# A change to a kernel

A Trainium2 kernel in raw Bass. Each change is traced through the code before it is run; then its result is given, and at the end why.

## The inputs

From the reference program:

~~~python
kernel_name = 'mk_early_fusion_d2_tok_img768_r4_3fa488'
~~~

The reference program's inputs, by name, type and shape:

~~~text
x: float32 [16, 1, 224, 224]
txt: float32 [16, 128, 192]
L0_tok_W: float32 [192, 256]
L0_attn_W_A: float32 [192, 12]
L0_attn_W_V: float32 [192, 192]
L0_attn_W_proj: float32 [192, 192]
L0_attn_b_proj: float32 [192]
L0_ffn_in_weight: float32 [768, 192]
L0_ffn_in_bias: float32 [768]
L0_ffn_out_weight: float32 [768, 192]
L1_attn_sc_token: float32 [1, 196, 192]
L1_attn_W_qkv: float32 [192, 576]
L1_attn_W_proj: float32 [192, 192]
L1_attn_b_proj: float32 [192]
L1_ffn_w_router: float32 [4, 192]
L1_ffn_gamma1: float32 [192]
L1_ffn_beta1: float32 [192]
L1_ffn_w1: float32 [1344, 192]
L1_ffn_b1: float32 [1344]
L1_ffn_w2: float32 [384, 960]
L1_ffn_b2: float32 [384]
~~~

## The kernel

This version passes the check below. Parts that the changes do not touch are left out, as marked.

~~~python
import numpy as np
import concourse.bass as bass
from concourse import mybir
from contextlib import ExitStack
B = 16
IMG, TXT, SC = 196, 128, 196
N = IMG + TXT
C = 192
P, T = 108, 3
KC = 96
KP = 128
H, D = 12, 16
NK1 = N + SC
TK1, KT1 = P, 5
LAST1 = NK1 - (KT1 - 1) * TK1
TK2, KT2 = P, T
FH = 768
FT = FH // 128
E, CAP = 4, N // 2
SCK = (128, C - 128)
PAD = 8 * ((CAP + 7) // 8) - CAP
ROUNDS = (CAP + PAD) // 8
NF = N // 2 + 1
FW = 82
SCALE = float(D) ** -0.5
Q_PARTS = (0, 0, 0, 1, 1, 2)
K_PARTS = (0, 1, 2, 0, 1, 0)
GROUPS = 3
NP = 12
EPS4, EPS5 = 1e-5, 1e-6
ORDER_1 = (
    "den ln2_1 m m m spread0 a s s v_0.0",
    "m s m s m p s v_0.1 s ln2_3 recip m m v_1.0 s s t2_0 a pack2 s",
    "s a m s t2_1 s m m m s shared hid0 hid1",
    "m m hid2 p hid3 hid4 hid5 norm m s m a s",
    "m spread1 proj4_0.0 proj4_0.1 m proj4_1 s out_0.0 ln4_0 s out_0.1 out_0.2 ln4_1 s out_0.3 ln4_2 a s s r",
    "m out_1.0 p m m m out_1.1 ln4_3 m a t4_0 ln3_0 t4_1 m s m s tok.0",
    "ln3_1 m s tok.1 m m s t5_0 ln3_3 hab m s a",
    "hc t5_1 log s exp m m t3_0 t3_1 m prob hx s s m m qk0 m ln1_0 s qk1 s qk2 m s s a s ln1_1 todram s prt s s s p",
    "r a s",
    "a s s t1_0 t1_1 ln1_3",
    "a",
    "s zv s val_0.0 val_0.1 zs p s val_1 m s m s zt m m m s dft_0.0 m p s m dft_0.1 m m s m dft_1.0 m m m s dft_1.1 m a",
    "of pack0 s s a m s s m",
    "m s a s inv_0.0 m s",
    "s pack1 inv_0.1 s inv_1.0 inv_1.1 r a p s proj_0.0 xload proj_0.1 proj_1 ln2_0 s",
)
OFF_1 = {"den": -1, "recip": -1, "spread": -1, "norm": -1, "proj4": -1, "ln4": -1, "hx": -1, "t4": -1, "t5": -1,
         "log": -1, "exp": -1, "prob": -1, "prt": -1, "v": 0, "pack2": 0, "hab": 0,
         "t2": 1, "hid": 1, "out": 1, "hc": 1, "ln3": 1, "t3": 1, "qk": 1, "todram": 1, "pack0": 1, "pack1": 1,
         "tok": 2, "ln1": 2, "t1": 2, "zv": 2, "val": 2, "zs": 2, "zt": 2, "dft": 2, "of": 2, "inv": 2,
         "proj": 2, "ln2_0": 2, "ln2": 1, "xload": 3}
ORDER_2 = (
    "a m m m v_0.0 s m den m s m pack2 v_0.1 m m s scale0 v_1.0 m scale1",
    "spread0 s m s m m s s qk0 s spread1 s recip p p p qk1 r a s s todram qk2",
    "a s",
    "m m m s s m out_0.0 p yload p s m m m s a s s norm m m m out_0.1",
    "out_0.2 m s m out_0.3 s s pack0 a",
    "r out_1.0 s out_1.1 s s a",
    "fin_0.0 s s m a s s m p",
    "p fin_0.1 s s a m s s m fin_1.0 s m s m m s hold end p hid0 hid1 pack1 m m m s tload hid2 m m",
    "a p hid3 r hid4 hid5",
)
OFF_2 = {"den": -1, "recip": -1, "spread": -1, "norm": -1, "fin": -1, "end": -1, "v": 0, "out": 0, "pack2": 0,
         "tload": 0, "hold": -1, "yload": 2, "scale": 1, "qk": 1, "hid": 1, "todram": 1, "pack0": 1, "pack1": 1}
BY_DVE = ("zt", "inv", "proj", "out", "proj4", "log", "prt", "fin", "qk")
BY_ACT = ("tok", "t1", "zv", "val", "dft", "t2", "hid", "t3", "v", "t4", "t5")
def has(i, lo, hi):
    return not isinstance(i, int) or lo <= i <= hi
def stem(name):
    return name.rstrip("0123456789").rstrip("_") if name[:2] != "ln" else name[:3]
def number(name):
    tail = name[len(name.rstrip("0123456789")):]
    return int(tail) if tail else 0
def base(step):
    return step if step in BY_DVE + BY_ACT else stem(step)
class Signal:
    def __init__(self, sem, per, primed=1, first=0):
        self.sem, self.per, self.primed, self.first, self.passed = sem, per, primed, first, 0
    def at(self, i, n):
        return (i + self.primed) * self.per + n
class Ring:
    def __init__(self, name, banks, uses, signal, first):
        self.banks, self.nb, self.side, self.shared = banks, banks.shape[1], 0, ()
        self.start = {use: u for u, (use, _) in enumerate(uses)}
        self.uses = [who for _, who in uses]
        self.full = signal(name + "_full", len(uses), first=first)
        self.free = {e: signal(f"{name}_free_{e}", self.uses.count(e), first=first) for e in sorted(set(self.uses))}
    def passed(self, n):
        self.full.passed = n
        for e, s in self.free.items():
            s.passed = self.uses[:n].count(e)
    def skip(self, eng, who, i, use):
        u = self.start[use]
        if who == "pe":
            for v in range(u - self.nb, u):
                self.emptied_at(eng, i if v >= 0 else i - 1, v % len(self.uses))
            eng.wait_ge(self.full.sem, self.full.at(i, u))
            eng.sem_inc(self.full.sem, 1)
        elif self.uses[u] == who:
            s = self.free[who]
            eng.wait_ge(s.sem, s.at(i, self.uses[:u].count(who)))
            eng.sem_inc(s.sem, 1)
    def emptied_at(self, eng, i, u):
        s = self.free[self.uses[u]]
        eng.wait_ge(s.sem, s.at(i, self.uses[:u + 1].count(self.uses[u])))
    def filled(self, eng, i, use):
        eng.wait_ge(self.full.sem, self.full.at(i, self.start[use] + 1))
    def emptied(self, eng, i, use):
        self.emptied_at(eng, i, self.start[use])
    def bank(self, eng, i, use):
        u = self.start[use]
        if self.sharing(i):
            self.emptied_at(eng, i if u else i - 1, u - 1 if u else len(self.uses) - 1)
            return self.banks[:, self.side, :]
        if u >= self.nb:
            self.emptied_at(eng, i, u - self.nb)
        else:
            p = len(self.uses) - 1
            while p % self.nb != u % self.nb:
                p -= 1
            self.emptied_at(eng, i - 1, p)
        return self.banks[:, u % self.nb, :]
    def at(self, i, use):
        return self.banks[:, self.side if self.sharing(i) else self.start[use] % self.nb, :]
    def sharing(self, i):
        return isinstance(i, int) and i in self.shared
# ... lines 128 to 130 left out
class Attention:
    def __init__(self, name, kt, rows, halves, values, order, offsets, lin, mps, signal, first):
        self.kt, self.rows, self.halves, self.values, self.offsets = kt, rows, halves, values, offsets
        self.mu = 4 * T if halves == 1 else 6 * T
        self.units = H * kt
        self.tile = [min(rows, (N if halves == 1 else NK1) - k * rows) for k in range(kt)]
# ... lines 137 to 139 left out
        for slot, words in enumerate(order):
            q = (slot // kt + 1) % GROUPS
            if slot % kt == 0:
                m = 0
            for word in words.split():
                step, _, part = word.partition(".")
                offset = offsets.get(step, offsets.get(base(step)))
                if self.begin is None and offset is not None and has(first + offset, 0, B - 1):
# ... lines 148 to 151 left out
                elif word == "a":
                    self.items.append(("a", (slot - 1) % (GROUPS * kt), 0))
# ... lines 154 to 178 left out
        self.summed = signal(name + "_summed", self.units)
# ... lines 180 to 190 left out
        self.scr_in = signal(name + "_scr_in", 128)
        self.pack_in = [signal(f"{name}_pack_in{q}", 64) for q in range(GROUPS)]
    def live(self, item, i):
# ... lines 194 to 198 left out
        return has({"s": i, "a": i - (what == GROUPS * self.kt - 1)}.get(kind, i + (what == 0 or kind == "m" and what[0] == 0)), 0, B - 1)
    def batch(self, i, q):
        return i if q else i + 1
def build(nc, A):
# ... lines 203 to 205 left out
    with ctx:
# ... lines 207 to 260 left out
        of = sb("of", [KP, 2, 2, C])
# ... lines 262 to 267 left out
        kpack = sb("kpack", [KP, H, NK1], bf16)
# ... lines 269 to 311 left out
        scr_k = dram("scr_k", (3, C, N), bf16)
# ... lines 313 to 318 left out
        one = Attention("own_shared", KT1, TK1, 2, v1, ORDER_1, OFF_1, lin, mps, signal, -2)
# ... lines 320 to 327 left out
        def item(eng, who, i, att, quad, sums, maxima, rows, step, entry):
# ... lines 329 to 332 left out
            elif kind == "a":
                j = i - 1 if what == GROUPS * att.kt - 1 else i
# ... lines 335 to 346 left out
            elif kind == "p":
                if isinstance(i, int) and i in PICKED[att is two]:
# ... lines 349 to 363 left out
        def woven(i):
            def held(entry):
# ... lines 366 to 368 left out
                return kind == "a" and what == two.kt - 1 and not any(x[1] == "proj4_1" for x in passed)
# ... lines 370 to 379 left out
        def turn(eng, run_one, run_two, start=None):
            for i in (B - 1, B):
                if start:
                    start()
                for att, entry in woven(i):
                    if att is one:
# ... lines 386 to 408 left out
        def comes_first(att, j):
            return att is two and isinstance(j, int) and j == 0
# ... lines 411 to 432 left out
        picks_in = signal("picks_in", 0)
        picked = signal("picked", 0)
        picks_out = signal("picks_out", 0)
        pick_sums = signal("pick_sums", 0)
        pick_step = signal("pick_step", 0)
        moe_in = signal("moe_in", 96)
        tail_in = signal("tail_in", 32)
        yT_ready = signal("yT_ready", 2)
        fin_ready = signal("fin_ready")
        stored = signal("stored", 16)
        held = signal("held")
        dve_link = signal("dve_link", 0)
        gate_pe, gate_pool, gate_sp = signal("gate_pe", 0), signal("gate_pool", 0), signal("gate_sp", 0)
        MEMSETS_POOL, SETUP_POOL, SETUP_DVE = 13, 17, 9
        block = ctx.enter_context(nc.Block())
        TOKENS = [(w_tok, A["w_tok"]), (ident, A["ident"])]
        FIRST = [(w_a, A["w_a"]), (w_v0, A["w_v0"]), (dft, A["dft"]),
                 (idft, A["idft"]), (w_p0, A["w_p0"])]
        LOADS = [
            (w_in, A["w_in"]), (b_in, A["b_in"]), (w_qkv, A["w_qkv"]), (w_out, A["w_out"]),
            (w_r, A["w_r"]), (gamma, A["gamma"]), (beta, A["beta"]), (w_p1, A["w_p1"]), (w_1, A["w_1"]),
            (cum, A["cum"]), (cum8, A["cum8"])]
        HALF = B * E // 2
        NFIRST, NLOAD = len(FIRST), len(LOADS) + 6
        w_2s = prob[:, 0:6, 0:C]
        w_2as = prob[:, 6:9, 0:C]
        def tiles2(bank):
            return bank.rearrange("p (t c) -> p t c", t=2)[:, :, 0:C]
        @block.sync
        def _(sp):
            for dst, src in TOKENS:
                sp.dma_start(dst.ap(), src).then_inc(loads_tok.sem, 16)
            for dst, src in FIRST:
                sp.dma_start(dst.ap(), src).then_inc(loads_first.sem, 16)
            for dst, src in LOADS[:4]:
                sp.dma_start(dst.ap(), src).then_inc(loads.sem, 16)
            sp.dma_start(xS[0:KC, :, N:NK1], A["sc"]).then_inc(loads.sem, 16)
            for dst, src in LOADS[4:]:
                sp.dma_start(dst.ap(), src).then_inc(loads.sem, 16)
            sp.dma_start(w_2[:, :, :], A["w_2"][:, 0]).then_inc(loads.sem, 16)
            sp.dma_start(w_2s, A["w_2"][:, 1]).then_inc(loads.sem, 16)
            sp.dma_start(w_2a[:, :, :], A["w_2a"][0]).then_inc(loads.sem, 16)
            sp.dma_start(w_2as, A["w_2a"][1]).then_inc(loads.sem, 16)
            sp.dma_start(b_2[:, :, :], A["b_2"].partition_broadcast(P)).then_inc(loads.sem, 16)
            def shared_keys():
                sp.wait_ge(setup_pool.sem, MEMSETS_POOL)
                sp.wait_ge(sc_pieces.sem, 2)
                for m in range(2):
                    sp.dma_start(scr_k[:, 128 * m:128 * m + SCK[m], 0:SC].rearrange("s p n -> p s n"),
                                 piece[0:SCK[m], m, :, 0:SC]).then_inc(sc_scr.sem, 16)
                sp.wait_ge(sc_scr.sem, 32)
                for r, s in enumerate(K_PARTS):
                    sp.dma_start(kpack[r * D:(r + 1) * D, :, N:NK1],
                                 scr_k[s, :, 0:SC].rearrange("(d h) n -> d h n", d=D)).then_inc(sc_pack.sem, 16)
                sp.wait_ge(sc_pack.sem, 16 * 6)
            def to_dram(att, j):
                sp.wait_ge(att.pack_in[-1].sem, att.pack_in[-1].at(j - 1, 64))
                if comes_first(att, j):
                    sp.wait_ge(one.pack_in[-1].sem, one.pack_in[-1].at(B - 1, 64))
                def queries(m, p1, r, n):
                    sp.dma_start(scr_q[r:r + n, 128 * m:128 * m + p1, :].rearrange("s p n -> p s n"),
                                 piece[0:p1, m, Q_PARTS[r]:Q_PARTS[r] + 1, :].broadcast_to([p1, n, N])).then_inc(att.scr_in.sem, 16)
                def keys(m, p0, c0, c1):
                    sp.dma_start(scr_k[:, c0:c1, :].rearrange("s p n -> p s n"),
                                 piece[p0:128, m, :, :]).then_inc(att.scr_in.sem, 16)
                for m, p1 in ((0, 128), (1, 64)):
                    sp.wait_ge(att.first.sem, att.first.at(j, m + 1))
                    queries(m, p1, 0, 3)
                for m, p1 in ((0, 128), (1, 64)):
                    sp.wait_ge(att.third.sem, att.third.at(j, m + 1))
                    queries(m, p1, 3, 2)
                    queries(m, p1, 5, 1)
                keys(1, 64, 0, 64)
                sp.wait_ge(att.third.sem, att.third.at(j, 3))
                keys(2, 0, 64, C)
            def pack(att, j, q):
                sp.wait_ge(att.scr_in.sem, att.scr_in.at(j, 128))
                sp.sem_inc(gate_sp.sem)
                sp.wait_ge(att.exped.sem, att.exped.at(j - 1, 4 * att.kt * (q + 1)))
                if comes_first(att, j):
# ... lines 513 to 518 stand in the diff
                                 ).then_inc(att.pack_in[q].sem, 16)
            def denominators(att, name, k, j):
                if name == "den":
                    sp.wait_ge(att.copied.sem, att.copied.at(j, GROUPS))
                    sp.wait_ge(att.inverted.sem, att.inverted.at(j - 1, 1))
                    if comes_first(att, j):
                        sp.wait_ge(one.inverted.sem, one.inverted.at(B - 1, 1))
                    sp.dma_start(dsm[:, :], av[D:128:32, :, :]).then_inc(att.den_in.sem, 16)
                elif k == 0:
                    sp.wait_ge(att.inverted.sem, att.inverted.at(j, 1))
                    sp.wait_ge(att.bc_in.sem, att.bc_in.at(j - 1, 64))
                    if comes_first(att, j):
                        sp.wait_ge(one.bc_in.sem, one.bc_in.at(B - 1, 64))
                    sp.dma_start(rec_d.rearrange("h (c e) -> (h c) e", e=36), drec[:, :]).then_inc(att.rec_out.sem, 16)
                else:
                    sp.wait_ge(att.rec_out.sem, att.rec_out.at(j, 16))
                    sp.wait_ge(att.normed.sem, att.normed.at(j - 1, 1))
                    if comes_first(att, j):
                        sp.wait_ge(one.normed.sem, one.normed.at(B - 1, 1))
                    for hd in range(4):
                        n = 32 if hd == 0 and att is one else D
                        sp.dma_start(bc[32 * hd:32 * hd + n, :, :], rec_d[hd].partition_broadcast(n)).then_inc(att.bc_in.sem, 16)
            def first_step(name, k, c, what, j, i):
                if name == "shared":
                    shared_keys()
                elif name == "todram":
                    to_dram(one, j)
                elif name in ("den", "spread"):
                    denominators(one, name, k, j)
                elif name == "pack":
                    pack(one, j, k)
                elif name == "hc":
                    front.emptied(sp, i, "out_1")
                    sp.wait_ge(hab_ready.sem, hab_ready.at(j - 1, 16))
                    sp.dma_start(hc[:, :, :], h[:, :, :]).then_inc(hc_ready.sem, 16)
                elif name == "hab":
                    front.emptied(sp, i, "proj4_1")
                    sp.wait_ge(hc_ready.sem, hc_ready.at(j, 16))
                    sp.dma_start(hab[:, :, :], hc[:, :, :]).then_inc(hab_ready.sem, 16)
                elif name == "hx":
                    sp.wait_ge(hx_ready.sem, hx_ready.at(j, 1))
                    sp.dma_start(hx_d[j], hx[:, :, :]).then_inc(spilled.sem, 16)
                elif name == "prt":
                    front.emptied(sp, i, "prt")
                    sp.sem_inc(gate_sp.sem)
                    sp.dma_start(pr_d[bass.ds(j * E, E), :], prT[:, :]).then_inc(spilled.sem, 16)
                elif name == "t5" and k == 1:
                    front.emptied(sp, i, "t5_1")
                    sp.dma_start(y_d[j], yA[:, :, :]).then_inc(spilled.sem, 16)
            def counts(j):
                for k, a, b, e in ((0, 0, 24, 0), (0, 24, 48, 1), (0, 48, 96, 2), (1, 0, 96, 3), (1, 96, 97, 0)):
                    sp.dma_start(cntb[a:b, k, :], cnt_d[j, e].partition_broadcast(b - a)).then_inc(moe_in.sem, 16)
            def fetch_picks(k):
                sp.wait_ge(spilled.sem, spilled.at(B // 2 * (k + 1) - 1, 48))
                sp.dma_start(pall[HALF * k:HALF * (k + 1), :], pr_d[HALF * k:HALF * (k + 1), :]).then_inc(picks_in.sem, 16)
            def store_picks(k):
                sp.wait_ge(picked.sem, 4 * k + 3)
                sp.dma_start(cnt_d.rearrange("b e n -> (b e) n")[HALF * k:HALF * (k + 1), :],
                             cntall[HALF * k:HALF * (k + 1), :]).then_inc(picks_out.sem, 16)
                sp.wait_ge(picked.sem, 4 * k + 4)
                sp.dma_start(gm_d[:, :, B * 4 * k:B * 4 * (k + 1)], gmall[:, :, B * 4 * k:B * 4 * (k + 1)]).then_inc(picks_out.sem, 16)
                sp.wait_ge(picks_out.sem, 32 * (k + 1))
            def begin_second():
                store_picks(0)
                sp.dma_start(yB[:, :, :], y_d[0]).then_inc(moe_in.sem, 16)
                counts(0)
            def second_step(name, k, c, what, j, i):
                if name == "yload":
                    sp.wait_ge(yT_ready.sem, yT_ready.at(j - 1, 2))
                    sp.dma_start(yB[:, :, :], y_d[j]).then_inc(moe_in.sem, 16)
                    counts(j)
                elif name == "todram":
                    to_dram(two, j)
                elif name in ("den", "spread"):
                    denominators(two, name, k, j)
                elif name == "pack":
                    pack(two, j, k)
                elif name == "end":
                    sp.wait_ge(fin_ready.sem, fin_ready.at(j, 1))
                    sp.dma_start(A["out"][j].rearrange("(t p) c -> p t c", p=P), fin[:, :, :]).then_inc(stored.sem, 16)
# ... lines 599 to 610 left out
        def _(pool):
# ... lines 612 to 616 left out
            FEW = ((of[64:KP, :, :, :], 0.0), (aT[KC:KP, :, :], 0.0), (aT[KC:KC + 1, :, :], 1.0), (minus_half[:, :, :], -0.5))
            REST = ((xS[KC:KP, :, :], 0.0), (v1[:, :, :, :], 0.0), (kpack[KC:KP, :, :], 0.0), (yA[KC:KP, :, :], 0.0),
                    (v1[:, 0:KT1 - 1, :, D:D + 1], 1.0), (v1[0:LAST1, KT1 - 1, :, D:D + 1], 1.0),
                    (kpack[6 * D:6 * D + 3, :, :], 1.0), (yA[KC:KC + 1, :, :], 1.0), (bc[:, :, :], 1.0))
# ... lines 621 to 643 left out
            def parts(att, ring, j, i, m):
                ring.emptied(pool, i, f"qk{m}")
                pool.wait_ge(att.scr_in.sem, att.scr_in.at(j, 0))
                if comes_first(att, j):
                    pool.wait_ge(one.scr_in.sem, one.scr_in.at(B - 1, 128))
# ... lines 649 to 660 left out
                w = 2 if n == 3 else 1
                pool.wait_ge(vars_known[n].sem, vars_known[n].at(j, w))
                nc.gpsimd.tensor_tensor(root[n][:, 0:w, :], vars4[:, n, 0:w, :], minus_half[:, 0:w, :],
                                        ALU.pow).then_inc(root_known[n].sem, 1)
            def first_step(name, k, c, what, j, i):
                if name == "shared":
                    shared_pieces()
                    both_layers()
                elif name in ("ln1", "ln2", "ln3", "ln4"):
                    if k == 1:
                        reciprocal_roots(number(name) - 1, j)
                        if name == "ln1" and isinstance(i, int) and i == -2:
                            pool.wait_ge(root_known[0].sem, root_known[0].at(j, 1))
                            pool.wait_ge(ln1_done.sem, ln1_done.at(j, 1))
                            memsets(REST, len(FEW))
                elif name == "xload":
                    front.filled(pool, i, "tok")
                    pool.wait_ge(ln1_done.sem, ln1_done.at(j - 1, 1))
                    front.emptied(pool, i, "proj_1")
                    pool.sem_inc(gate_pool.sem)
                    load_x(j)
                elif name == "hx":
                    pool.wait_ge(ln4_done.sem, ln4_done.at(j, 1))
                    pool.wait_ge(spilled.sem, spilled.at(j, 0))
                    nc.gpsimd.tensor_tensor(hx[:, :, :], ha[:, :, :], xna[:, :, :], ALU.add).then_inc(hx_ready.sem, 1)
                elif name == "qk":
                    parts(one, front, j, i, k)
            def second_step(name, k, c, what, j, i):
                if name == "qk":
                    parts(two, moe, j, i, k)
                elif name == "hold":
                    moe.emptied(pool, i - 1, "out_1")
                    if comes_first(two, j):
                        pool.wait_ge(hab_ready.sem, hab_ready.at(B - 1, 16))
                    pool.wait_ge(fin_ready.sem, fin_ready.at(j - 1, 1))
                    pool.sem_inc(gate_pool.sem)
                    nc.gpsimd.tensor_copy(acc2[:, :, :], acc[:, :, :]).then_inc(held.sem, 1)
            none = (nothing,) * 4
            first_loop(pool, lambda i: iteration(pool, "pool", i, one, *none, first_step), {})
            turn(pool, lambda i, x: item(pool, "pool", i, one, *none, first_step, x), lambda i, x: item(pool, "pool", i, two, *none, second_step, x))
            second_loop(pool, lambda i: iteration(pool, "pool", i, two, *none, second_step), {})
            pool.wait_ge(x_in.sem, x_in.at(B - 1, 48))
        @block.scalar
        def _(act):
            for s in primed:
                act.sem_inc(s.sem, s.at(s.first, 0) + s.passed)
            def shared_keys():
                for m, p in enumerate(SCK):
                    act.wait_ge(setup_pe.sem, m + 1)
                    nc.scalar.copy(piece[0:p, m, 0, 0:SC], mps[0:p, m, 0:SC]).then_inc(sc_first.sem, 1)
                act.wait_ge(setup_pool.sem, MEMSETS_POOL)
                for m, p in enumerate((TK1, LAST1)):
                    act.wait_ge(setup_pe.sem, m + 3)
                    nc.scalar.copy(v1[0:p, KT1 - 2 + m, :, 0:D],
                                   sps[0:p, m, 0:C].rearrange("p (h d) -> p h d", d=D)).then_inc(setup_act.sem, 1)
            def transposed(ring, i, what, dst, k):
                ring.filled(act, i, what)
                nc.scalar.copy(dst[0:KC, k, 0:N], ring.at(i, what)[0:KC, 0:N]).then_inc(ring.free["act"].sem, 1)
            def hidden(ring, i, what, f, bias):
                ring.filled(act, i, what)
                nc.scalar.activation(g[:, f, :], ring.at(i, what)[:, 0:N], ACT.Gelu,
                                     bias=b_in[:, f:f + 1] if bias else 0.0).then_inc(ring.free["act"].sem, 1)
            def first_parts(att, ring, j, i, what, m):
                ring.filled(act, i, what)
                if att is one and isinstance(j, int) and j == 0:
                    act.wait_ge(sc_scr.sem, 32)
                if comes_first(att, j):
                    act.wait_ge(one.scr_in.sem, one.scr_in.at(B - 1, 128))
                act.wait_ge(att.scr_in.sem, att.scr_in.at(j, 0))
                nc.scalar.copy(piece[:, m, 0, :], ring.at(i, what)[:, 0:N]).then_inc(att.first.sem, 1)
            def values(att, ring, j, i, what, k):
                act.wait_ge(att.summed.sem, att.summed.at(j, 0))
                if comes_first(att, j):
                    act.wait_ge(one.summed.sem, one.summed.at(B - 1, one.units))
                ring.filled(act, i, what)
                for s in range(2 - k):
                    done = nc.scalar.copy(att.values[0:att.rows, 2 * k + s, :, 0:D],
                                          tiles2(ring.at(i, what))[0:att.rows, s, :].rearrange("p (h d) -> p h d", d=D))
                done.then_inc(ring.free["act"].sem, 1)
            def by_two(ring, i, what, k, dst):
# ... lines 741 to 749 stand in the diff
                if name == "tok":
                    front.filled(act, i, "tok")
                    act.wait_ge(x_in.sem, x_in.at(j, 48))
                    b = tiles2(front.at(i, "tok"))
                    nc.scalar.copy(hin[:, 0, :], b[0:P, 0, :])
                    nc.scalar.copy(hin[0:IMG - P, 1, :], b[0:IMG - P, 1, :]).then_inc(front.free["act"].sem, 1)
                elif name == "t1":
                    transposed(front, i, what, xT1, k)
                elif name == "t2":
                    transposed(front, i, what, xT2, k)
                elif name == "t3":
                    transposed(front, i, what, xS, k)
                elif name == "t4":
                    transposed(front, i, what, xTa, k)
                elif name == "inv":
                    front.filled(act, i, what)
                    front.emptied(act, i - 1, what)
                    nc.scalar.copy(even[:, k, :], front.at(i, what)[0:KC, 0:N // 2]).then_inc(even_ready.sem, 1)
                elif name == "zv":
                    act.wait_ge(nmz_ready.sem, nmz_ready.at(j, 1))
                    nc.scalar.activation(zexp[:, :], front.at(i, "zv")[0:H, 0:N], ACT.Exp, bias=nmz[:, 0:1],
                                         accum_out=zsum[:, 0:1]).then_inc(front.free["act"].sem, 1)
                elif name == "val":
                    by_two(front, i, what, k, vz)
                elif name == "dft":
                    front.filled(act, i, what)
                    nc.scalar.copy(vf[:, k, :, :], front.at(i, what)[0:FW].rearrange("p (f c) -> p f c", f=2)[:, :, 0:C + H]
                                   ).then_inc(front.free["act"].sem, 1)
                elif name == "hid":
                    hidden(front, i, what, k, True)
                elif name == "qk":
                    first_parts(one, front, j, i, what, k)
                elif name == "v":
                    values(one, front, j, i, what, k)
                elif name == "exp":
                    act.wait_ge(lg_ready.sem, lg_ready.at(j, 1))
                    nc.scalar.activation(pr[:, :, :], lg[:, :, :], ACT.Exp).then_inc(pe_ready.sem, 1)
                elif name == "t5":
                    act.wait_ge(spilled.sem, spilled.at(j, 0))
                    front.filled(act, i, what)
                    nc.scalar.activation(yA[0:KC, k, :], front.at(i, what)[0:KC, 0:N], ACT.Identity,
                                         bias=beta[:, k:k + 1], scale=gamma[:, k:k + 1]).then_inc(front.free["act"].sem, 1)
            def second_step(name, k, c, what, j, i):
                if c != two.parts[what] - 1:
                    return
                if name == "hid":
                    moe.filled(act, i, "out_1")
                    if comes_first(two, j):
                        front.filled(act, B - 2, "out_1")
                    hidden(moe, i, what, k, False)
                elif name == "qk":
                    first_parts(two, moe, j, i, what, k)
                elif name == "v":
                    values(two, moe, j, i, what, k)
            def quad(att, i, n):
                if att is one and isinstance(i, int) and i == 0 and n == 0:
                    act.wait_ge(setup_pool.sem, SETUP_POOL)
                if comes_first(att, i) and n == 0:
                    act.wait_ge(one.summed.sem, one.summed.at(B - 1, one.units))
                act.wait_ge(att.scored.sem, att.scored.at(i, n + 1))
                act.wait_ge(att.summed.sem, att.summed.at(i, n - NP + 1))
                rows = att.tile[n // 4 % att.kt]
                nc.scalar.activation(prob[0:rows, n % NP, :], sps[0:rows, n % 2, 0:N], ACT.Exp,
                                     scale=SCALE).then_inc(att.exped.sem, 1)
            def sums(att, j, i, slot):
                if slot % att.kt == att.kt - 1:
                    q = slot // att.kt
                    act.wait_ge(att.summed.sem, att.summed.at(j, 4 * (slot + 1)))
                    if q == 0 and att is one:
                        att.lin.emptied(act, i, "proj4_1")
                    elif q == 0:
                        act.wait_ge(att.normed.sem, att.normed.at(i - 1, 1))
                        if comes_first(att, j):
                            front.emptied(act, B, "proj4_1")
                    nc.scalar.copy(av[:, q, :], aps[:, 0:N]).then_inc(att.copied.sem, 1)
            def rows(att, i, q):
                att.mps.filled(act, i, ("r", q))
                act.wait_ge(att.rows_in.sem, att.rows_in.at(att.batch(i, q), 16 * q))
                if q == 0 and comes_first(att, att.batch(i, q)):
                    act.wait_ge(one.rows_in.sem, one.rows_in.at(B - 1, 16 * GROUPS))
                nc.scalar.copy(mT[:, :], att.mps.at(i, ("r", q))[0:12, 0:N // 2].bitcast(bf16)).then_inc(att.mps.free["act"].sem, 1)
                att.mps.emptied(act, i, ("r", q))
                act.dma_start(qpack[6 * D:6 * D + 3, 4 * q:4 * q + 4, :], mT[:, :]).then_inc(att.rows_in.sem, 16)
# ... lines 833 to 838 left out
        def _(dve):
# ... lines 840 to 884 left out
            def rests(att, ring, j, i, what, m):
                ring.filled(dve, i, what)
                dve.wait_ge(att.first.sem, att.first.at(j, m + 1))
                if att is one and isinstance(j, int) and j == 0:
# ... lines 889 to 920 left out
            def first_step(name, k, c, what, j, i):
# ... lines 922 to 942 left out
                elif name == "zv":
                    front.filled(dve, i, "zv")
                    nc.vector.tensor_reduce(nmz[:, 0:1], front.at(i, "zv")[0:H, 0:N], AX.X, ALU.max,
                                            negate=True).then_inc(nmz_ready.sem, 1)
                elif name == "zs":
                    front.emptied(dve, i, "zv")
# ... lines 949 to 951 left out
                elif name == "zt":
                    front.filled(dve, i, "zt")
                    nc.vector.tensor_copy(vz[0:P, :, C:C + H], front.at(i, "zt")[0:P, 0:T * H]
                                          .rearrange("p (t h) -> p t h", t=T)).then_inc(free, 1)
                elif name == "of":
                    front.emptied(dve, i, "dft_1")
                    def times(dst, part, other):
                        return nc.vector.tensor_tensor(
                            dst.rearrange("p f (h d) -> p f h d", d=D),
                            vf[:, part, :, 0:C].rearrange("p f (h d) -> p f h d", d=D),
                            vf[:, other, :, C:C + H].rearrange("p f (h a) -> p f h a", a=1).broadcast_to([FW, 2, H, D]),
                            ALU.mult)
                    times(of[0:FW, 0], 0, 0)
                    times(of[0:FW, 1], 1, 0)
                    link(times(ta[:, :, :], 1, 1))
                    link(nc.vector.tensor_tensor(of[0:FW, 0], of[0:FW, 0], ta[:, :, :], ALU.add))
                    link(times(ta[:, :, :], 0, 1))
                    nc.vector.tensor_tensor(of[0:FW, 1], of[0:FW, 1], ta[:, :, :], ALU.subtract).then_inc(of_ready.sem, 1)
# ... lines 970 to 1104 left out
        def _(pe):
# ... lines 1106 to 1154 left out
            def quad(att, i, n):
                kt = att.kt
                q, k = divmod(n // 4, kt)
                rows = att.tile[k]
                if n == 0 and att is one and isinstance(i, int) and i == 0:
# ... lines 1160 to 1162 left out
                if n % (4 * kt) == 0:
                    pe.wait_ge(att.rows_in.sem, att.rows_in.at(i, 16 * (q + 1)))
                pe.wait_ge(att.exped.sem, att.exped.at(i, n - 1))
                mm(sps[0:rows, n % 2, 0:N], kpack[:, 4 * q + n % 4, k * att.rows:k * att.rows + rows],
                   qpack[:, 4 * q + n % 4, :], start=True, stop=True).then_inc(att.scored.sem, 1)
            def sums(att, j, i, slot):
                kt = att.kt
                q, k = divmod(slot, kt)
# ... lines 1171 to 1176 left out
                for n in range(4 * slot, 4 * slot + 4):
                    hd = n % 4
                    pe.wait_ge(att.exped.sem, att.exped.at(j, n + 1))
                    mm(aps[32 * hd:32 * hd + 32, 0:N], att.values[:, k, 4 * q + hd, :], prob[:, n % NP, :],
                       start=k == 0, stop=k == kt - 1).then_inc(att.summed.sem, 1)
            def maxima(att, i, q, n):
                use = ("m", q, n)
                if n == 0:
                    if att is one and isinstance(i, int) and i == -1:
# ... lines 1186 to 1190 left out
                    pe.wait_ge(att.pack_in[q].sem, att.pack_in[q].at(att.batch(i, q), 64))
# ... lines 1192 to 1196 left out
                for s, (hd, t) in enumerate(divmod(u, T) for u in units):
                    done = mm(bank[0:P, s * SC:s * SC + k1 - k0], qpack[0:6 * D, 4 * q + hd, t * P:(t + 1) * P],
                              kpack[0:6 * D, 4 * q + hd, k0:k1], start=True, stop=True)
# ... lines 1200 to 1210 left out
            def first_step(name, k, c, what, j, i):
# ... lines 1212 to 1228 left out
                elif name == "zv":
# ... lines 1230 to 1239 left out
                elif name == "zt":
# ... lines 1241 to 1246 left out
                elif name == "dft":
                    front.emptied(pe, i, "val_1")
                    front.emptied(pe, i, "zt")
# ... lines 1250 to 1255 left out
                elif name == "inv":
                    pe.wait_ge(of_ready.sem, of_ready.at(j, 1))
                    b = front.bank(pe, i, what) if c == 0 else front.at(i, what)
                    for n in range(2):
                        done = mm(b[0:KC, 256 * c:256 * c + N // 2], of[:, n, c, k * KC:(k + 1) * KC], idft[:, n, c, :],
# ... lines 1261 to 1346 left out
def kernel(**inputs):
# ... lines 1348 to 1358 left out
    def by_heads(w):
        w = _np.pad(w.reshape(GROUPS, 4, D, C), ((0, 0), (0, 0), (0, 32 - D), (0, 0)))
# ... lines 1361 to 1378 left out
    heads = _np.arange(C).reshape(H, D).T.reshape(-1)
    heads = _np.concatenate([heads, C + heads, 2 * C + _np.arange(C)])
    mlp = _np.concatenate([_np.arange(FH), FH + heads])
    arrays = {
# ... lines 1383 to 1393 left out
        "w_p1": with_bias(by_heads(a["L1_attn_W_proj"]), a["L1_attn_b_proj"], D, 0),
# ... lines 1395 to 1417 left out
~~~

## The check

Each version is built for the chip and then run in the instruction-level simulator with its race detector on. The run must end, and the outputs must be finite and agree with the reference within bounds. A version can fail by a data race, a semaphore race, a deadlock, NaN or inf, wrong values, a read of memory that it has not written, or a refusal by the build. The simulator fills memory that was never written with NaN and refuses most reads of bytes that still belong to an earlier tile.

## Change 1, to the kernel above

~~~diff
--- before.py
+++ after.py
@@ -513,6 +513,8 @@
                     sp.wait_ge(one.exped.sem, one.exped.at(B - 1, 4 * KT1 * (q + 1)))
                 sp.dma_start(qpack[0:6 * D, 4 * q:4 * q + 4, 0:N],
                              scr_q.rearrange("s (d h) n -> (s d) h n", d=D)[:, 4 * q:4 * q + 4, :]).then_inc(att.pack_in[q].sem, 16)
+                if att is one and q == 0:
+                    return
                 for r, n in ((0, 3), (3, 2), (5, 1)):
                     sp.dma_start(kpack[r * D:(r + n) * D, 4 * q:4 * q + 4, 0:N],
                                  scr_k[0:n].rearrange("s (d h) n -> (s d) h n", d=D)[:, 4 * q:4 * q + 4, :]
@@ -741,9 +743,18 @@
                 tiles = slice(0, 2) if k == 0 else slice(2, 3)
                 ring.filled(act, i, what)
                 nc.scalar.copy(dst[0:P, tiles, 0:C], tiles2(ring.at(i, what))[0:P, 0:2 - k]).then_inc(ring.free["act"].sem, 1)
+            def first_keys(j):
+                act.wait_ge(one.scr_in.sem, one.scr_in.at(j, 128))
+                act.wait_ge(one.summed.sem, one.summed.at(j - 1, 4 * one.kt))
+                for r, n in ((0, 3), (3, 2), (5, 1)):
+                    act.dma_start(kpack[r * D:(r + n) * D, 0:4, 0:N],
+                                  scr_k[0:n].rearrange("s (d h) n -> (s d) h n", d=D)[:, 0:4, :]).then_inc(one.pack_in[0].sem, 16)
             def first_step(name, k, c, what, j, i):
                 if name == "shared":
                     shared_keys()
+                    return
+                if name == "pack" and k == 0:
+                    first_keys(j)
                     return
                 if c != one.parts[what] - 1:
                     return
~~~

### Trace

1. Hunk by hunk.
   - Hunk 1: for `att is one` and `q == 0`, SP's `pack` returns after the `qpack` DMA. The three key DMAs into `kpack[..., 0:4, 0:N]` leave the SP queue.
   - Hunk 2: ACT gains `first_keys(j)`, with waits on `one.scr_in` and `one.summed` and three DMAs from `scr_k` to `kpack`, each adding 16 to `one.pack_in[0]`. It is called at the word `pack0`. The `return` after `shared_keys()` stays.

2. Count on `pack_in[0]`. SP gives 16 and ACT 3·16 = 48, total 64. That matches `signal(..., 64)` and PE's `pe.wait_ge(att.pack_in[q].sem, att.pack_in[q].at(att.batch(i, q), 64))`. The partition ranges are 0:48, 48:80 and 80:96, as before. The count closes.

3. Can increments of batches j and j+1 mix on it? SP's share of j+1 waits for `exped.at(j, 20)`. Those exps need scores of batch j, which PE issues after the maxima's wait for all 64 of j. ACT's share waits for `summed.at(j, 20)`, which sits behind the same exps. No mixing.

4. Is `kpack` group 0 free when ACT overwrites it? Its readers for j-1 are the maxima and the 20 scores of q = 0. `one.summed.at(j - 1, 4 * one.kt)` is 20 sums, each behind `exped.at(j, n + 1)`, hence behind the score matmuls. Maxima precede them on PE, where the Trainium skill states that matmuls complete in program order. For j = 0 the value is (−1+1)·60+20 = 20. `summed` has first 0, so the `primed` loop would raise it to at(0, 0) = 60 if it is listed there. WAR closes.

5. Is `scr_k` ready, and safe from the next `to_dram`? `one.scr_in.at(j, 128)` covers eight DMAs of 16, so the data has landed. The next overwrite follows `att.first.at(j + 1, 1)`, an ACT copy at `qk0` in slot 7. In ACT program order it comes after batch j's group-0 exps, which depend on `pack_in[0]` reaching 64. Closed.

6. Where does ACT reach `pack0`, compared with PE's need for it? `ORDER_1` has 15 slots, 0 to 14. Slot 11 is `s zv s val_0.0 val_0.1 zs p s val_1 m s m s zt m m m s dft_0.0 ...`; slot 12 is `of pack0 s s a m s s m`. For slots 10–14, `q = (slot // kt + 1) % GROUPS` = (2+1)%3 = 0, and `batch(i, 0)` is i+1. Counting `m` in those slots: slot 11 has 14, slot 12 has 2, slot 13 has 2, sum 18 = `6 * T` = `mu`. So the first `m` of slot 11 is n = 0 of group 0 for batch i+1, and it carries PE's wait for `pack_in[0].at(i + 1, 64)`.
   `OFF_1` gives `pack0` offset 1, so it supplies the same batch i+1, but one slot later in the word order.

7. Did that hang before? SP issued all four DMAs. SP's waits at `pack0` are `scr_in.at(i + 1, 128)` and `exped.at(i, 20)`, both from earlier work, so SP could run ahead while PE stood at the first `m`.

8. Can ACT also run ahead to `pack0`? In slot 11, after that `m`, ACT must serve `s` with `act.wait_ge(att.scored.sem, att.scored.at(i, n + 1))`, and `dft` with `front.filled(act, i, what)`. Both are signalled by PE matmuls that follow the blocked `m` in PE's stream.
   First trip with live group-0 maxima, i = −1: `s` is not live for batch −1, but `dft` has offset 2, so j = 1 is live, and maxima and `pack0` serve batch 0. `pack_in[0]` is at 64 if primed to at(0, 0), and SP adds 16, giving 80; PE needs (0+1)·64+64 = 128. PE waits at `m`. ACT waits at `dft_0` for PE's `front` full count. The missing 48 come only from `first_keys(0)`, behind that wait on ACT.

9. Could another instruction release it? The only increments that add those 48 are ACT's three DMAs; SP returns before its own. The middle of the item walk is left out, but the printed `live`, `batch` and word counts fit one shared order per engine. In a middle trip the `s` right after the first `m` closes the same cycle.

10. Other places. SBUF and DRAM are legal for an ACT-issued plain DMA by the Trainium skill's DMA page. `two` keeps its own path, and the `return` after `shared_keys()` skips nothing matching `shared`. The buffer hazards closed; the cycle of step 8 is certain on every schedule: PE waits on ACT's key DMAs, and ACT waits on PE's `dft` matmuls behind that wait. The forecast is a deadlock in the prologue at i = −1.

Verdict before the run: it deadlocks (chance of passing: 4 in 100).

### Result

The version deadlocked.

~~~text
DeadlockException: Deadlock detected!
simulate(): machine quiescent with 19 timeline(s) still parked — deadlock:
  core 0 I-12206: parked on SemWait { wait: SyncWait { sync_type: semaphore, id: 121, ant_name: Some("own_shared_pack_in0"), wait_mode: sem_ge_imm, wait_value: Some(128), wait_reg: None }, receive_overhead_ns: 12 }
  core 0 I-124: parked on SemWait { wait: SyncWait { sync_type: semaphore, id: 102, ant_name: Some("own_shared_lin_free_dve"), wait_mode: sem_ge_imm, wait_value: Some(44), wait_reg: None }, receive_overhead_ns: 0 }
  core 0 I-1428: parked on SemWait { wait: SyncWait { sync_type: semaphore, id: 102, ant_name: Some("own_shared_lin_free_dve"), wait_mode: sem_ge_imm, wait_value: Some(42), wait_reg: None }, receive_overhead_ns: 8 }
  core 0 I-2301: parked on SemWait { wait: SyncWait { sync_type: semaphore, id: 100, ant_name: Some("own_shared_lin_full"), wait_mode: sem_ge_imm, wait_value: Some(109), wait_reg: None }, receive_overhead_ns: 8 }
  core 0 I-7053: parked on SemWait { wait: SyncWait { sync_type: semaphore, id: 103, ant_name: Some("own_shared_mps_full"), wait_mode: sem_ge_imm, wait_value: Some(153), wait_reg: None }, receive_overhead_ns: 7 }
[cut]
~~~

## Trying a fix

Step 8 found it: `own_shared_pack_in0` parked at 128 is PE's maxima wait for batch 0, one `m` earlier than `first_keys(0)`. The repair must put the word `pack0` before slot 11's first `m`, where ACT can still reach it. The message is cut.

~~~diff
--- before.py
+++ after.py
@@ -41,6 +41,6 @@
     "a s s t1_0 t1_1 ln1_3",
     "a",
-    "s zv s val_0.0 val_0.1 zs p s val_1 m s m s zt m m m s dft_0.0 m p s m dft_0.1 m m s m dft_1.0 m m m s dft_1.1 m a",
-    "of pack0 s s a m s s m",
+    "s zv s val_0.0 val_0.1 zs p s val_1 pack0 m s m s zt m m m s dft_0.0 m p s m dft_0.1 m m s m dft_1.0 m m m s dft_1.1 m a",
+    "of s s a m s s m",
     "m s a s inv_0.0 m s",
     "s pack1 inv_0.1 s inv_1.0 inv_1.1 r a p s proj_0.0 xload proj_0.1 proj_1 ln2_0 s",
~~~

ACT now issues the keys before any later `s` or `dft` can depend on PE's blocked `m`. Its waits rest on `todram` in slot 7 and the group-0 sums finished by slot 5, so no cycle returns. SP has no printed word between the two places. The 64 count and the buffer ordering stay as traced. The remaining risk is the left-out walk and weaving, or a race hidden by the deadlock; a pass is likely. Chance of passing: 85 in 100.

The patched version passed the check.

The pass confirms that ACT issues the keys in time under the moved word; the patched version was not run on a chip. It cures the fault, keeps the ACT queue, and gives up ACT's freedom to pass that point before `scr_in` is full. "one `m` earlier" is false: slot 11 alone has 14 `m` before `of pack0`. "must put the word" is too strong: calling `first_keys` from another early word might serve. That SP has nothing to do between the two places rests partly on the left-out item walk, which handles the word `p` in slot 11.

## Why change 1 failed

The deciding rule comes from the code: an instruction supplying an awaited increment must not sit, in its own queue, behind a wait on the waiter's later work. Before the change SP issued all four DMAs, and its printed steps up to `pack0` have no wait on PE's matmuls in slot 11 of the same trip. The Trainium skill gives each engine one instruction stream and lets TensorE pull only LDWEIGHTS ahead, so a chip would hang too (not run).

The trace in hindsight. The forecast of a deadlock was right, and step 8 decided it. The message gives the awaited value, not the count reached. That priming gives 64 follows from the passing patched version, where the four DMAs of batch 0 add only 64 towards the same 128. Step 6's counts hold: 14 + 2 + 2 = 18 = 6·T. Step 4 rested partly on the unprinted membership of `primed`, and step 9 on the unprinted item walk, which the result supports. The patched version closes step 4's value: its ACT waits for 20 on `summed` at j = 0 before any sum is made, so priming must have met that wait.

To carry over. When DMAs move from one engine's queue to another in a kernel with a shared word order, compare the issuing word's place with the first wait on its semaphore, and check whether the new issuer blocks in between on the waiter's later work.
